# A change to a kernel

A Trainium2 kernel in raw Bass. Each change is traced through the code before it is run; then its result is given, and at the end why.

## The inputs

The reference program's inputs, by name, type and shape:

~~~text
x: float32 [64, 128, 256]
ctx_1024: float32 [64, 128, 256]
L0_xattn_igate_w: float32 [4, 768]
L0_xattn_igate_b: float32 [4]
L0_xattn_fgate_w: float32 [4, 768]
L0_xattn_fgate_b: float32 [4]
L0_xattn_out_w: float32 [256]
L0_ffn_weight: float32 [256, 256]
L1_xattn_Wq: float32 [256, 256]
L1_xattn_Wkv: float32 [256, 512]
L1_ffn_w_gate: float32 [1024, 256]
L1_ffn_w_up: float32 [1024, 256]
L1_ffn_w_down: float32 [256, 1024]
~~~

## The kernel

This version passes the check below. Parts that the changes do not touch are left out, as marked.

~~~python
from contextlib import ExitStack
import concourse.bass as bass
from concourse import mybir
P = 128
B = 64
E = 256
NH = 4
DH = E // NH
EC = E // P
GB = 4
NG = B // GB
INNER = 1024
IC = INNER // P
AUG = DH + 1
VG = E + 2 * NH + NH
BANKS = 8
LN_EPS = 1e-5
NORM_EPS = 1e-8
Q_EPS = 1e-5
ROUND = 12582912.0
ALU = mybir.AluOpType
ACT = mybir.ActivationFunctionType
AX = mybir.AxisListType
# ... lines 24 to 26 left out
AHEAD = {"TQ", "TT", "VG", "GA", "MB"}
def uses(*stages):
    per = {"TT": 2, "GA": 1, "MB": 1}
    return [(s, i) for s in stages for i in range(per.get(s, GB))]
STAGES = ("QK", "DX", "TQ", "U", "TT", "T1", "F0", "VG", "T2", "SC", "GA", "WT", "MB", "O")
FIRST = uses(*[s for s in STAGES if s in AHEAD])
BODY = uses(*STAGES)
LAST = uses(*[s for s in STAGES if s not in AHEAD])
ROUNDS = len(BODY) // BANKS
assert len(BODY) % BANKS == 0 and len(FIRST) <= 2 * BANKS
class Banks:
    def __init__(self, order, start, before):
        count = [sum(1 for i in range(start) if i % BANKS == k) for k in range(BANKS)]
        self.at = {}
        for i, use in enumerate(order):
            k = (start + i) % BANKS
            count[k] += 1
            self.at[use] = (k, count[k] + before)
    def __call__(self, stage, i=0):
        return self.at[(stage, i)]
def build(nc, x, ctx_in, ig_w, ig_b, fg_w, fg_b, out_w, w0, wq, wkv, w_gate, w_up, w_down, out):
    with ExitStack() as ctx:
        def sb(name, shape, dt=F32):
            return ctx.enter_context(nc.sbuf_tensor(name, shape, dt))
        def sem(name):
            return ctx.enter_context(nc.semaphore(name))
        ps = [ctx.enter_context(nc.psum_tensor(f"bank{k}", [P, 512], F32)) for k in range(BANKS)]
# ... lines 54 to 56 left out
        before = sb("before", [P, P])
# ... lines 58 to 62 left out
        magic = sb("magic", [P, 1])
        WX = sb("WX", [P, EC, VG])
        WGQ = sb("WGQ", [P, EC, 2 * NH])
        gate_bias = sb("gate_bias", [P, 2 * NH])
        GT = sb("GT", [P, EC, E])
        W0T = sb("W0T", [P, EC, E], F16)
        WGU = sb("WGU", [P, EC, 2, INNER], BF16)
        WD = sb("WD", [P, IC, E], BF16)
        head_scale = sb("head_scale", [P, E])
        mean_abs = sb("mean_abs", [P, 4])
# ... lines 73 to 82 left out
        xg = sb("xg", [P, 2, GB, E])
        cg = sb("cg", [P, 2, GB, E])
# ... lines 85 to 105 left out
        D = sb("D", [P, GB, NH, P])
        C = sb("C", [P, GB, NH, P])
# ... lines 108 to 168 left out
        am_ready = sem("am_ready")
        sstep = sem("sstep")
        spl_ready = sem("spl_ready")
        m_ready = sem("m_ready")
        thr_ready = sem("thr_ready")
        maxed = sem("maxed")
        exped = sem("exped")
        inved = sem("inved")
        FB = 4
        fx = xg
        fst = sb("fst", [P, FB, 6])
        fmv = sb("fmv", [P, FB, 2])
        fve = sb("fve", [P, FB])
        frs = sb("frs", [P, FB])
        fn = qn
        famax = sb("famax", [P, FB])
        fainv = sb("fainv", [P, FB])
        fscale = sb("fscale", [P, FB])
        fs127 = sb("fs127", [P, FB])
        fback = sb("fback", [P, 2, FB, 2])
        fr = hh
        fq = sb("fq", [P, 2, FB, E], BF16)
        fqT = sb("fqT", [P, 2, EC, P], BF16)
        fsil = D[:, :, :, :].rearrange("p b h s -> p (b h s)").rearrange("p (i k n) -> p i k n", i=2, k=2)
        fh = raw[:, :, :].rearrange("p r n -> p (r n)").rearrange("p (i n) -> p i n", i=2)
        fhr = wtmp[:, :, :].rearrange("p r n -> p (r n)").rearrange("p (i n) -> p i n", i=2)
        fhq = sb("fhq", [P, 2, INNER], BF16)
        fhT = sb("fhT", [P, 2, INNER], BF16)
        hmax = sb("hmax", [P, FB])
        hinv = sb("hinv", [P, FB])
        hscale = sb("hscale", [P, FB])
        hback = sb("hback", [P, FB])
        fo = [x3, x1]
        f_in = [sem(f"f_in{p}") for p in range(2)]
        f_out = sem("f_out")
        f_st = sem("f_st")
        f_mv = sem("f_mv")
        f_ve = sem("f_ve")
        f_rs = sem("f_rs")
        f_n = sem("f_n")
        f_am = sem("f_am")
        f_sc = sem("f_sc")
        f_r = sem("f_r")
        f_q = sem("f_q")
        f_sil = sem("f_sil")
        f_g = sem("f_g")
        f_h = sem("f_h")
        f_hm = sem("f_hm")
        f_hs = sem("f_hs")
        f_hr = sem("f_hr")
        f_hq = sem("f_hq")
        fsc1 = sem("fsc1")
        fsc2 = sem("fsc2")
# ... lines 222 to 224 left out
        held = {"dve": sem("held_dve"), "pool": sem("held_pool")}
        def hold(name, eng, semaphore, value):
            eng.wait_ge(semaphore, value)
            eng.sem_inc(held[name], 1)
        block = ctx.enter_context(nc.Block())
        def grp(t, g):
            return t[bass.ds(g * GB, GB), :, :].rearrange("b s e -> s b e")
        def schedule(eng, turn):
            first = Banks(FIRST, 0, 0)
            turn(first, None, 0, 0)
            with eng.Fori(0, NG // 2 - 1) as j:
                for p in range(2):
                    g = 2 * j + p
                    turn(Banks(BODY, len(FIRST), g * ROUNDS), g, g + 1, p)
            turn(Banks(BODY, len(FIRST), (NG - 2) * ROUNDS), NG - 2, NG - 1, 0)
            turn(Banks(LAST, len(FIRST), (NG - 1) * ROUNDS), NG - 1, None, 1)
        def feed_forward(eng, turn):
            turn(0, 0, True, False)
            with eng.Fori(0, NG // 2 - 1) as j:
                for p in range(2):
                    turn(2 * j + p + 1, 1 - p, False, False)
            turn(NG - 1, 1, False, True)
        @block.sync
        def _(sp):
            sp.dma_start(grow[0:NH, :], ig_w).then_inc(wload[0], 16)
            sp.dma_start(grow[NH:2 * NH, :], fg_w).then_inc(wload[0], 16)
            sp.dma_start(brow[:, 0:NH], ig_b.rearrange("(o n) -> o n", o=1)).then_inc(wload[0], 16)
            sp.dma_start(brow[:, NH:], fg_b.rearrange("(o n) -> o n", o=1)).then_inc(wload[0], 16)
            sp.dma_start(orow[:, :], out_w.rearrange("(o n) -> o n", o=1)).then_inc(wload[0], 16)
            sp.dma_start(WX[:, :, 0:E], wkv[:, E:].rearrange("(c p) n -> p c n", p=P)).then_inc(wload[0], 16)
            sp.dma_start(raw[:, 0:2, :], wq.rearrange("(c p) n -> p c n", p=P)).then_inc(wload[1], 16)
            sp.dma_start(raw[:, 2:4, :], wkv[:, 0:E].rearrange("(c p) n -> p c n", p=P)).then_inc(wload[1], 16)
            sp.dma_start(raw[:, 4:6, :], w0.rearrange("(c p) n -> p c n", p=P)).then_inc(wload[2], 16)
            sp.dma_start(xg[:, 0, :, :], grp(x, 0)).then_inc(x_in[0], 16)
            sp.dma_start(cg[:, 0, :, :], grp(ctx_in, 0)).then_inc(c_in[0], 16)
            sp.wait_ge(wpe, 4)
            sp.wait_ge(tern, 1)
            sp.dma_start(raw[:, :, :], w_gate.rearrange("(c p) n -> p c n", p=P)).then_inc(wload[3], 16)
            sp.wait_ge(tern, 2)
            sp.dma_start(raw[:, :, :], w_up.rearrange("(c p) n -> p c n", p=P)).then_inc(wload[4], 16)
            sp.wait_ge(tern, 3)
            sp.dma_start(raw[:, :, :].rearrange("p (c k) n -> p c (k n)", c=2),
                         w_down.rearrange("(c p) n -> p c n", p=P)).then_inc(wload[5], 16)
            def load(g, p):
                if True:
                    sp.wait_ge(x3_ready, GB * g - GB)
                sp.dma_start(xg[:, p, :, :], grp(x, g)).then_inc(x_in[p], 16)
                sp.dma_start(cg[:, p, :, :], grp(ctx_in, g)).then_inc(c_in[p], 16)
            def store(g):
                sp.wait_ge(x3_ready, GB * g + GB)
                sp.dma_start(grp(out, g), x3[:, :, :]).then_inc(x_out, 16)
            sp.dma_start(xg[:, 1, :, :], grp(x, 1)).then_inc(x_in[1], 16)
            sp.dma_start(cg[:, 1, :, :], grp(ctx_in, 1)).then_inc(c_in[1], 16)
            with sp.Fori(0, NG // 2 - 1) as j:
                for p in range(2):
                    g = 2 * j + p
                    sp.wait_ge(x3_ready, GB * g + GB)
                    sp.dma_start(grp(out, g), x3[:, :, :]).then_inc(x_out, 16)
                    sp.dma_start(xg[:, p, :, :], grp(x, g + 2)).then_inc(x_in[p], 16)
                    sp.dma_start(cg[:, p, :, :], grp(ctx_in, g + 2)).then_inc(c_in[p], 16)
            store(NG - 2)
            store(NG - 1)
            sp.wait_ge(x_out, 16 * NG)
            for g in range(2):
                sp.dma_start(fx[:, g, :, :], grp(out, g)).then_inc(f_in[g], 16)
            def turn(g, p, more):
                sp.wait_ge(fclear[7], FB * g + FB + 1)
                sp.dma_start(grp(out, g), fo[p][:, :, :]).then_inc(f_out, 16)
                if more:
                    sp.dma_start(fx[:, p, :, :], grp(out, g + 2)).then_inc(f_in[p], 16)
            turn(0, 0, True)
            with sp.Fori(0, NG // 2 - 2) as j:
                for p in range(2):
                    turn(2 * j + p + 1, 1 - p, True)
            turn(NG - 3, 1, True)
            turn(NG - 2, 0, False)
            turn(NG - 1, 1, False)
            sp.wait_ge(f_out, 16 * NG)
        @block.tensor
        def _(pe):
            pe.wait_ge(consts, 1)
            pe.wait_ge(wprep, 1)
            for c in range(EC):
                pe.transpose(ps[0][:, 8 * c:8 * c + 8], grow[:, c * P:(c + 1) * P], ident[0:8, 0:8])
                mm = pe.transpose(ps[0][:, 16 + 8 * c:24 + 8 * c], gsum[:, c * P:(c + 1) * P], ident[0:8, 0:8])
            mm.then_inc(wpe, 1)
            pe.matmul(ps[1][:, 0:8], ones[0:1, :], brow[:, :], start=True, stop=True)
            pe.matmul(ps[1][:, 128:128 + E], ones[0:1, :], orow[:, :], start=True, stop=True).then_inc(wpe, 1)
            pe.wait_ge(wload[1], 32)
            for w in range(2):
                for r in range(EC):
                    for c in range(EC):
                        mm = pe.transpose(ps[2 + w][:, c * E + r * P:c * E + (r + 1) * P],
                                          raw[:, 2 * w + r, c * P:(c + 1) * P], ident[:, :])
                mm.then_inc(wpe, 1)
            pe.wait_ge(wcopy, 4)
            for f in range(EC):
                for c in range(EC):
                    mm = pe.matmul(ps[4][:, f * E:(f + 1) * E], wtmp[:, 2 + c, f * P:(f + 1) * P],
                                   wtmp[:, c, :], start=(c == 0), stop=(c == EC - 1))
            mm.then_inc(wpe, 1)
            def ternary(n, rows, cols):
                pe.wait_ge(wprep, 2 + n)
                pe.matmul(ps[5][:, n:n + 1], ones[:, :], part_abs[:, n:n + 1],
                          start=True, stop=True).then_inc(wpe, 1)
                pe.wait_ge(tern, n + 1)
                pb = [ps[6][:, :].bitcast(BF16), ps[7][:, :].bitcast(BF16)]
# ... lines 332 to 345 left out
            pe.wait_ge(ready, 3)
            def turn(bank, g, n, par):
                q = (1 - par) if g is not None else 0
                def open_(stage, i=0):
                    k, value = bank(stage, i)
                    pe.wait_ge(clear[k], value)
                    return ps[k]
                def shut(mm, stage, i=0):
                    mm.then_inc(full[bank(stage, i)[0]], 1)
                def moved(stage, i=0):
                    k, value = bank(stage, i)
                    pe.wait_ge(clear[k], value + 1)
# ... lines 358 to 477 left out
            psh = [ps[k][:, :].bitcast(BF16) for k in range(BANKS)]
            def quant_t(i, s, p):
                pe.wait_ge(f_q, i + 1)
                pe.wait_ge(fclear[bTq], i + 1)
                for c in range(EC):
                    mm = pe.transpose(psh[bTq][:, c * P:(c + 1) * P], fq[:, p, s % FB, c * P:(c + 1) * P], ident_h[:, :])
                mm.then_inc(ffull[bTq], 1)
            def gate_up(i, s):
                pe.wait_ge(fclear[bTq], i + 2)
                for half in range(2):
                    for which, k in ((0, bG[half]), (1, bU[half])):
                        pe.wait_ge(fclear[k], i + 1)
                        for c in range(EC):
                            mm = pe.matmul(ps[k][:, :], fqT[:, s % 2, c, :],
                                           WGU[:, c, which, half * 512:(half + 1) * 512],
                                           start=(c == 0), stop=(c == EC - 1))
                        mm.then_inc(ffull[k], 1)
            def down(i, s):
                pe.wait_ge(f_hq, i + 1)
                for half in range(2):
                    k = bH[half]
                    pe.wait_ge(fclear[k], i + 1)
                    for c in range(4):
                        cc = 4 * half + c
                        mm = pe.transpose(psh[k][:, c * P:(c + 1) * P], fhq[:, s % 2, cc * P:(cc + 1) * P], ident_h[:, :])
                    mm.then_inc(ffull[k], 1)
                pe.wait_ge(fclear[bO], i + 1)
                for cc in range(IC):
                    if cc % 4 == 0:
                        pe.wait_ge(fclear[bH[cc // 4]], i + 2)
                    mm = pe.matmul(ps[bO][:, 0:E], fhT[:, s % 2, cc * P:(cc + 1) * P], WD[:, cc, :],
                                   start=(cc == 0), stop=(cc == IC - 1))
                mm.then_inc(ffull[bO], 1)
            quant_t(0, 0, 0)
            def ffn_turn(g, p, first, last):
                for s in range(FB):
                    i = FB * g + s
                    gate_up(i, s)
                    if s < FB - 1:
                        quant_t(i + 1, s + 1, p)
                    elif not last:
                        quant_t(i + 1, 0, 1 - p)
                    if s or not first:
                        down(i - 1, s + 3)
            feed_forward(pe, ffn_turn)
            down(B - 1, 3)
        @block.scalar
        def _(act):
            act.wait_ge(wpe, 1)
            for c in range(EC):
                act.activation(WGQ[:, c, :], ps[0][:, 8 * c:8 * c + 8], ACT.Copy, scale=8.0)
                a = act.activation(WX[:, c, E:E + 8], ps[0][:, 16 + 8 * c:24 + 8 * c], ACT.Copy)
            a.then_inc(wcopy, 1)
            act.wait_ge(wpe, 2)
            act.activation(gate_bias[:, :], ps[1][:, 0:8], ACT.Copy)
            act.activation(head_scale[:, :], ps[1][:, 128:128 + E], ACT.Copy, bias=1.0).then_inc(wcopy, 1)
            for w in range(2):
                act.wait_ge(wpe, 3 + w)
                act.activation(wtmp[:, 2 * w:2 * w + 2, :], ps[2 + w][:, :].rearrange("p (c n) -> p c n", c=2),
                               ACT.Copy).then_inc(wcopy, 1)
            act.wait_ge(wpe, 5)
            act.activation(GT[:, :, :], ps[4][:, :].rearrange("p (c n) -> p c n", c=2), ACT.Copy,
                           scale=1.0 / 16.0).then_inc(wcopy, 1)
            pb = [ps[6][:, :].bitcast(BF16), ps[7][:, :].bitcast(BF16)]
            pe_count = 5
            for n, cols in enumerate((2, 2, 2, 8)):
                pe_count += 1
                for c in range(cols):
                    pe_count += 1
                    act.wait_ge(wpe, pe_count)
                    dst = (W0T[:, c, :] if n == 0 else WGU[:, c, n - 1, :] if n < 3 else WD[:, c, :])
                    act.activation(dst, pb[c % 2][:, 0:(E if n in (0, 3) else INNER)], ACT.Copy).then_inc(wcopy, 1)
            act.wait_ge(wcopy, 19)
            act.sem_inc(ready, 1)
            def turn(bank, g, n, par):
                q = (1 - par) if g is not None else 0
                def filled(stage, i=0):
                    k, value = bank(stage, i)
                    act.wait_ge(full[k], value)
                    return ps[k], clear[k]
                for stage in STAGES:
# ... lines 559 to 597 left out
                    if stage == "T2":
                        for b in range(GB):
                            o, done = filled("T2", b)
                            act.activation(x2T[:, b, :], o[:, 0:E], ACT.Copy).then_inc(done, 1)
                        if n is not None:
                            act.wait_ge(gstep, 4 * n + 3)
                            act.activation(gexp[:, :, :], gabs[:, :, :], ACT.Exp, scale=-1.0).then_inc(g_exp, 1)
                            act.wait_ge(g_exp, n + 1)
                            act.activation(glog[:, :, :], gexp[:, :, :], ACT.Ln, bias=1.0).then_inc(g_log, 1)
                    if stage == "VG" and g is None:
                        act.wait_ge(gstep, 4 * n + 3)
                        act.activation(gexp[:, :, :], gabs[:, :, :], ACT.Exp, scale=-1.0).then_inc(g_exp, 1)
                        act.wait_ge(g_exp, n + 1)
                        act.activation(glog[:, :, :], gexp[:, :, :], ACT.Ln, bias=1.0).then_inc(g_log, 1)
                    if stage == "SC":
                        for b in range(GB):
                            o, done = filled("SC", b)
                            act.wait_ge(maxed, GB * g + b + 1)
                            act.activation(ew[:, b, :], o[:, 0:P], ACT.Exp, bias=negmax[:, b:b + 1],
                                           accum_out=esum[:, b:b + 1]).then_inc(done, 1)
            schedule(act, turn)
            act.sem_inc(phase1, 1)
            act.wait_ge(phase1, 2)
            def fin(k, i):
                act.wait_ge(ffull[k], i + 1)
            def ffn_a(i, s, p):
                fin(0, i)
                act.activation(fqT[:, s % 2, :, :], ps[0][:, :].bitcast(BF16)[:, 0:E].rearrange("p (c t) -> p c t", c=EC),
                               ACT.Copy).then_inc(fclear[0], 1)
                for half in range(2):
                    k = 1 + 2 * half
                    fin(k, i)
                    act.activation(fsil[:, s % 2, half, :], ps[k][:, :], ACT.Silu,
                                   scale=fback[:, p, s % FB, 0:1]).then_inc(fclear[k], 1)
            def ffn_b(i, s):
                act.wait_ge(f_hs, i + 1)
                act.activation(fhr[:, s % 2, :], fh[:, s % 2, :], ACT.Identity, scale=hscale[:, s % FB:s % FB + 1],
                               bias=magic[:, 0:1]).then_inc(f_hr, 1)
                for half in range(2):
                    k = 5 + half
                    fin(k, i)
                    act.activation(fhT[:, s % 2, half * 512:(half + 1) * 512], ps[k][:, :].bitcast(BF16)[:, 0:512],
                                   ACT.Copy).then_inc(fclear[k], 1)
            def ffn_turn(g, p, first, last):
                for s in range(FB):
                    ffn_a(FB * g + s, s, p)
                    if s or not first:
                        ffn_b(FB * g + s - 1, s + 3)
            feed_forward(act, ffn_turn)
            ffn_b(B - 1, 3)
        @block.gpsimd
        def _(pool):
            pool.memset(ident[:, :], 0.0)
            pool.memset(below[:, :], -1.0)
            pool.memset(ident_h[:, :], 0.0)
            pool.memset(upto[:, :], 1.0)
            pool.memset(before[:, :], 1.0)
            pool.memset(minus_half[:, :], -0.5)
            pool.memset(magic[:, :], ROUND)
            pool.memset(ones[:, :], 1.0)
            pool.memset(pick[:, :, :], 0.0)
# ... lines 659 to 663 left out
            for c in range(EC):
                last = pool.memset(WX[:, c, E + 2 * NH:VG], 0.0)
            last.then_inc(sel0, 1)
            pool.wait_ge(sel0, 1)
            pool.memset(below[0:32, 0:1], 0.0)
            pool.memset(below[0:64, 1:2], 0.0).then_inc(sel0, 1)
            pool.wait_ge(sel0, 2)
            for c in range(EC):
                for k in range(2):
                    last = pool.memset(WX[k * DH:(k + 1) * DH, c, E + 2 * NH + 2 * c + k:E + 2 * NH + 2 * c + k + 1],
                                       1.0 / DH)
            last.then_inc(sel0, 1)
            pool.wait_ge(sel0, 3)
            n = 3
# ... lines 678 to 692 left out
            def power(i, group):
                pool.wait_ge(veps[i], group + 1)
                pool.tensor_tensor(rs[i][:, :], ve[i][:, :], minus_half[:, 0:GB], ALU.pow).then_inc(rstd[i], 1)
            def turn(bank, g, n, par):
                q = (1 - par) if g is not None else 0
                if n is not None:
                    power(0, n)
                if g is not None:
                    for b in range(GB):
                        k, value = bank("DX", b)
                        hold("pool", pool, clear[k], value + 1)
                        pool.affine_select(out=D[:, b, :, :], in_=D[:, b, :, :], compare_op=ALU.is_ge, fill=0.0,
                                           base=0, pattern=[[0, NH], [1, P]],
                                           channel_multiplier=-1).then_inc(d_cut, 1)
                    pool.wait_ge(h_var, g + 1)
                    pool.tensor_tensor(hr[:, :], hv[:, :], minus_half[:, :], ALU.pow).then_inc(h_rstd, 1)
                    power(1, g)
                if n is not None:
                    for b in range(GB):
                        k, value = bank("VG", b)
                        pool.wait_ge(clear[k], value + 1)
                        mean = vg[q][:, b, E + 2 * NH:VG].unsqueeze(2).broadcast_to([P, NH, DH])
                        pool.tensor_tensor(vaug[q][:, b, :, 0:DH], cg[:, q, b, :].rearrange("p (h d) -> p h d", h=NH),
                                           mean, ALU.subtract).then_inc(vaug_ready, 1)
                if g is not None:
                    power(2, g)
                if n is not None:
                    hold("pool", pool, am_ready, n + 1)
                    pool.tensor_copy(hi_b[:, :, :], am[:, :, :]).then_inc(sstep, 1)
                    source, part, rest = am, hi_b, r1
                    for k in range(2):
                        hold("pool", pool, sstep, 6 * n + 3 * k + 1)
                        pool.tensor_scalar(rest[:, :, :], part[:, :, :], below[0:96, k:k + 1], None,
                                           ALU.mult).then_inc(sstep, 1)
                        pool.wait_ge(sstep, 6 * n + 3 * k + 2)
                        pool.tensor_tensor(rest[:, :, :], rest[:, :, :], source[:, :, :], ALU.add).then_inc(sstep, 1)
                        hold("pool", pool, sstep, 6 * n + 3 * k + 3)
                        if k == 0:
                            pool.tensor_copy(mid_b[:, :, :], r1[:, :, :]).then_inc(sstep, 1)
                            source, part, rest = r1, mid_b, r2
                    pool.tensor_copy(spl[q][:, :, :], r2[:, :, :]).then_inc(spl_ready, 1)
            schedule(pool, turn)
            def ffn_pow(g):
                pool.wait_ge(f_ve, g + 1)
                pool.tensor_tensor(frs[:, :], fve[:, :], minus_half[:, 0:FB], ALU.pow).then_inc(f_rs, 1)
            def ffn_round(i, s):
                hold("pool", pool, f_hr, i + 1)
                pool.tensor_scalar(fhq[:, s % 2, :], fhr[:, s % 2, :], ROUND, None, ALU.subtract).then_inc(f_hq, 1)
            ffn_pow(0)
            def ffn_turn(g, p, first, last):
                for s in range(FB):
                    if s or not first:
                        ffn_round(FB * g + s - 1, s + 3)
                    if s == 0 and not last:
                        ffn_pow(g + 1)
            feed_forward(pool, ffn_turn)
            ffn_round(B - 1, 3)
        @block.vector
        def _(dve):
            dve.wait_ge(wload[0], 96)
            dve.tensor_tensor(gsum[:, :], grow[:, E:2 * E], grow[:, 2 * E:3 * E], ALU.add).then_inc(wprep, 1)
            chain = [0]
            def link(ins):
                chain[0] += 1
                ins.then_inc(hstep, 1)
                dve.wait_ge(hstep, chain[0])
            pe_count = 5
            for n, (rows, count) in enumerate(((2, E * E), (8, INNER * E), (8, INNER * E), (8, INNER * E))):
                off = 4 if n == 0 else 0
                w = raw[:, off:off + rows, :]
# ... lines 763 to 768 left out
                dve.tensor_reduce(part_abs[:, n:n + 1], w, AX.XY, ALU.add,
                                  apply_absolute_value=True).then_inc(wprep, 1)
                pe_count += 1
                dve.wait_ge(wpe, pe_count)
                link(dve.tensor_scalar(mean_abs[:, n:n + 1], ps[5][:, n:n + 1], 1.0 / count, Q_EPS, ALU.mult, ALU.max))
                link(dve.reciprocal(mean_inv[:, n:n + 1], mean_abs[:, n:n + 1]))
                link(dve.tensor_scalar(t, w, mean_inv[:, n:n + 1], ROUND, ALU.mult, ALU.add))
                link(dve.tensor_scalar(t, t, ROUND, 1.0, ALU.subtract, ALU.min))
# ... lines 777 to 784 left out
            def statistics(i, src, group):
                for b in range(GB):
                    dve.bn_stats(st[i][:, b, :], src[:, b, :]).then_inc(stats[i], 1)
                hold("dve", dve, stats[i], GB * group + GB)
                for b in range(GB):
                    dve.bn_aggr(mv[i][:, b, :], st[i][:, b, :]).then_inc(aggr[i], 1)
                dve.wait_ge(aggr[i], GB * group + GB)
                dve.tensor_scalar(ve[i][:, :], mv[i][:, :, 1], LN_EPS, 64.0 if i == 0 else 1.0,
                                  ALU.add, ALU.mult).then_inc(veps[i], 1)
            def normalise(i, dst, src, group, done):
                dve.wait_ge(rstd[i], group + 1)
                for b in range(GB):
                    dve.tensor_scalar(dst[:, b, :], src[:, b, :], mv[i][:, b, 0:1], rs[i][:, b:b + 1],
                                      ALU.subtract, ALU.mult).then_inc(done, 1)
            def turn(bank, g, n, par):
                q = (1 - par) if g is not None else 0
                def filled(stage, i=0):
                    k, value = bank(stage, i)
                    dve.wait_ge(full[k], value)
                    return ps[k], clear[k]
# ... lines 805 to 808 left out
                if g is not None:
# ... lines 810 to 852 left out
                    for b in range(GB):
                        k, value = bank("T1", b)
                        dve.wait_ge(hi_ready, GB * g + b + 1)
                        dve.tensor_tensor(nlo[:, b, :], ps[k][:, 0:E], nhi[:, b, :],
                                          ALU.subtract).then_inc(clear[k], 1)
                    for b in range(GB):
                        o, done = filled("F0", b)
# ... lines 860 to 865 left out
                if n is not None:
# ... lines 867 to 876 left out
                    dve.tensor_copy(igr[:, :, 0:16].rearrange("p k (b h) -> p k b h", b=GB),
                                    gates[:, :, 0:NH].unsqueeze(1).broadcast_to(rep)).then_inc(g_ready, 1)
                    dve.tensor_scalar(gneg[:, :, :], gneg[:, :, :], 0.0, None, ALU.max).then_inc(gstep, 1)
                    dve.wait_ge(gstep, 4 * n + 4)
                    dve.wait_ge(g_log, n + 1)
                    dve.tensor_tensor(nlf[:, :, 0:16].rearrange("p k (b h) -> p k b h", b=GB),
                                      gneg[:, :, :].unsqueeze(1).broadcast_to(rep),
                                      glog[:, :, :].unsqueeze(1).broadcast_to(rep), ALU.add).then_inc(g_ready, 1)
                if g is not None:
                    for b in range(GB):
                        k, value = bank("SC", b)
                        dve.wait_ge(full[k], value)
                        dve.tensor_reduce(negmax[:, b:b + 1], ps[k][:, 0:P], AX.X, ALU.max,
                                          negate=True).then_inc(maxed, 1)
                if n is not None:
                    k, value = bank("GA")
# ... lines 893 to 895 left out
                    dve.wait_ge(am_ready, n + 1)
                    dve.tensor_tensor(mT[:, :], ncs[0:16, :], am[0:16, 1, :], ALU.subtract).then_inc(m_ready, 1)
                if g is not None:
                    for b in range(GB):
                        o, done = filled("WT", b)
                        dve.tensor_copy(ewT[:, b, :], o[:, 0:P]).then_inc(done, 1)
                    dve.reciprocal(einv[:, :], esum[:, :]).then_inc(inved, 1)
                    dve.wait_ge(inved, g + 1)
                    if not isinstance(g, int) or g > 0:
                        dve.wait_ge(x_out, 16 * g)
                    for b in range(GB):
                        o, done = filled("O", b)
                        dve.scalar_tensor_tensor(out=x3[:, b, :], in0=o[:, 0:E], scalar=einv[:, b:b + 1],
                                                 in1=x2[:, b, :], op0=ALU.mult, op1=ALU.add).then_inc(done, 1)
                    k, value = bank("O", GB - 1)
                    dve.wait_ge(clear[k], value + 1)
                    dve.sem_inc(x3_ready, GB)
            schedule(dve, turn)
            dve.sem_inc(phase1, 1)
            def ffn_norm(g, p, step):
                if step == 0:
                    dve.wait_ge(f_in[p], 8 * (g - p) + 16)
                    for b in range(FB):
                        dve.bn_stats(fst[:, b, :], fx[:, p, b, :]).then_inc(f_st, 1)
                    hold("dve", dve, f_st, GB * g + GB)
                    for b in range(FB):
                        dve.bn_aggr(fmv[:, b, :], fst[:, b, :]).then_inc(f_mv, 1)
                    dve.wait_ge(f_mv, GB * g + GB)
                    dve.tensor_scalar(fve[:, :], fmv[:, :, 1], LN_EPS, None, ALU.add).then_inc(f_ve, 1)
                if step == 1:
                    dve.wait_ge(f_rs, g + 1)
                    for b in range(FB):
                        dve.tensor_scalar(fn[:, b, :], fx[:, p, b, :], fmv[:, b, 0:1], frs[:, b:b + 1],
                                          ALU.subtract, ALU.mult).then_inc(f_n, 1)
                    dve.wait_ge(f_n, GB * g + GB)
                    dve.tensor_reduce(famax[:, :], fn[:, :, :], AX.X, ALU.max,
                                      apply_absolute_value=True).then_inc(f_am, 1)
                if step == 2:
                    dve.wait_ge(f_am, g + 1)
                    dve.tensor_scalar(fscale[:, :], famax[:, :], Q_EPS, None, ALU.max).then_inc(f_sc, 1)
                    dve.wait_ge(f_sc, 3 * g + 1)
                    dve.reciprocal(fainv[:, :], fscale[:, :]).then_inc(f_sc, 1)
                    dve.tensor_scalar(fback[:, p, :, 0], fscale[:, :], mean_abs[:, 1:2], 1.0 / 127.0,
                                      ALU.mult, ALU.mult)
                    dve.tensor_scalar(fback[:, p, :, 1], fscale[:, :], mean_abs[:, 2:3], 1.0 / 127.0,
                                      ALU.mult, ALU.mult).then_inc(fsc1, 1)
                    dve.wait_ge(f_sc, 3 * g + 2)
                    dve.tensor_scalar(fs127[:, :], fainv[:, :], 127.0, None, ALU.mult).then_inc(f_sc, 1)
                    dve.wait_ge(f_sc, 3 * g + 3)
                    for b in range(FB):
                        dve.tensor_scalar(fr[:, b, :], fn[:, b, :], fs127[:, b:b + 1], ROUND,
                                          ALU.mult, ALU.add).then_inc(f_r, 1)
                    dve.wait_ge(fsc1, g + 1)
                    for b in range(FB):
                        dve.wait_ge(f_r, GB * g + b + 1)
                        dve.tensor_scalar(fq[:, p, b, :], fr[:, b, :], ROUND, None, ALU.subtract).then_inc(f_q, 1)
            def ffn_mul(i, s, p):
                for half in range(2):
                    k = 2 + 2 * half
                    dve.wait_ge(ffull[k], i + 1)
                    dve.wait_ge(fclear[k - 1], i + 2)
                    ins = dve.scalar_tensor_tensor(out=fh[:, s % 2, half * 512:(half + 1) * 512], in0=ps[k][:, :],
                                             scalar=fback[:, p, s % FB, 1:2], in1=fsil[:, s % 2, half, :],
                                             op0=ALU.mult, op1=ALU.mult)
                    ins.then_inc(fclear[k], 1)
                dve.wait_ge(fclear[4], i + 2)
                dve.tensor_reduce(hmax[:, s % FB:s % FB + 1], fh[:, s % 2, :], AX.X, ALU.max,
                                  apply_absolute_value=True).then_inc(f_hm, 1)
                dve.wait_ge(f_hm, i + 1)
                dve.tensor_scalar(hback[:, s % FB:s % FB + 1], hmax[:, s % FB:s % FB + 1], Q_EPS, None,
                                  ALU.max).then_inc(fsc2, 1)
                dve.wait_ge(fsc2, 3 * i + 1)
                dve.reciprocal(hinv[:, s % FB:s % FB + 1], hback[:, s % FB:s % FB + 1]).then_inc(fsc2, 1)
                dve.wait_ge(fsc2, 3 * i + 2)
                dve.tensor_scalar(hscale[:, s % FB:s % FB + 1], hinv[:, s % FB:s % FB + 1], 127.0, None,
                                  ALU.mult).then_inc(f_hs, 1)
                dve.tensor_scalar(hmax[:, s % FB:s % FB + 1], hback[:, s % FB:s % FB + 1], down_scale[:, 0:1], None,
                                  ALU.mult).then_inc(fsc2, 1)
            def ffn_out(i, s, g, p):
                if s % FB == 0 and (not isinstance(g, int) or g > 1):
                    dve.wait_ge(f_out, 16 * g - 16)
                dve.wait_ge(ffull[7], i + 1)
                dve.wait_ge(fsc2, 3 * i + 3)
                dve.scalar_tensor_tensor(out=fo[p][:, s % FB, :], in0=ps[7][:, 0:E],
                                         scalar=hmax[:, s % FB:s % FB + 1], in1=fx[:, p, s % FB, :],
                                         op0=ALU.mult, op1=ALU.add).then_inc(fclear[7], 1)
            for step in range(3):
                ffn_norm(0, 0, step)
            def ffn_turn(g, p, first, last):
                for s in range(FB):
                    i = FB * g + s
                    ffn_mul(i, s, p)
                    if s:
                        ffn_out(i - 1, s - 1, g, p)
                    elif not first:
                        ffn_out(i - 1, FB - 1, g - 1, 1 - p)
                    if s < 3 and not last:
                        ffn_norm(g + 1, 1 - p, s)
            feed_forward(dve, ffn_turn)
            ffn_out(B - 1, 3, NG - 1, 1)
_INS = ['x', 'ctx_1024', 'L0_xattn_igate_w', 'L0_xattn_igate_b', 'L0_xattn_fgate_w', 'L0_xattn_fgate_b',
        'L0_xattn_out_w', 'L0_ffn_weight', 'L1_xattn_Wq', 'L1_xattn_Wkv', 'L1_ffn_w_gate', 'L1_ffn_w_up',
        'L1_ffn_w_down']
_OUTS = [((64, 128, 256), 'float32')]
def kernel(**inputs):
    import numpy as _np
    import concourse.bacc as _bacc
    from concourse import mybir as _mybir
    from concourse.bass_utils import run_bass_kernel_spmd as _run
    nc = _bacc.Bacc("TRN2", target_bir_lowering=False, num_devices=1)
    arrays, args = {}, []
    for name in _INS:
        a = _np.ascontiguousarray(inputs[name])
        arrays[f"in_{name}_dram"] = a
        args.append(nc.dram_tensor(f"in_{name}_dram", a.shape, _mybir.dt.from_np(a.dtype), kind="ExternalInput").ap())
    for i, (shape, dtype) in enumerate(_OUTS):
        dt = _mybir.dt.from_np(_np.dtype(dtype))
        args.append(nc.dram_tensor(f"out_{i}_dram", shape, dt, kind="ExternalOutput").ap())
# ... lines 1014 to 1017 left out
~~~

## The check

Each version is built for the chip and then run in the instruction-level simulator with its race detector on. The run must end, and the outputs must be finite and agree with the reference within bounds. A version can fail by a data race, a semaphore race, a deadlock, NaN or inf, wrong values, a read of memory that it has not written, or a refusal by the build. The simulator fills memory that was never written with NaN and refuses most reads of bytes that still belong to an earlier tile. The race detector takes semaphore waits and drains, with what follows from them, as order. Queue order serves between TensorE's matmuls and transposes, except in the row-tile case below; on another engine it does not order a compute instruction's write after an earlier compute instruction's read, whatever the distance. It also counts as data races, when nothing orders them, two engines on one PSUM bank and 32-partition quadrant, reads included; two matmuls from different row tiles of one tiling mode into one bank and quadrant; and two Pool instructions in which different Q7 cores both read or both write the same 16 partitions, the cores being counted from each operand's start partition. A wait on an engine's compute instruction covers its earlier compute instructions. Most reads of SBUF or PSUM bytes last written under another tensor's name are refused, padding included.

## Change 1, to the kernel above

~~~diff
--- before.py
+++ after.py
@@ -175,7 +175,7 @@
         exped = sem("exped")
         inved = sem("inved")
         FB = 4
-        fx = xg
+        fx = [xg[:, 0, :, :], xg[:, 1, :, :], cg[:, 0, :, :], cg[:, 1, :, :]]
         fst = sb("fst", [P, FB, 6])
         fmv = sb("fmv", [P, FB, 2])
         fve = sb("fve", [P, FB])
@@ -199,7 +199,7 @@
         hscale = sb("hscale", [P, FB])
         hback = sb("hback", [P, FB])
         fo = [x3, x1]
-        f_in = [sem(f"f_in{p}") for p in range(2)]
+        f_in = [sem(f"f_in{p}") for p in range(4)]
         f_out = sem("f_out")
         f_st = sem("f_st")
         f_mv = sem("f_mv")
@@ -240,10 +240,11 @@
             turn(Banks(LAST, len(FIRST), (NG - 1) * ROUNDS), NG - 1, None, 1)
         def feed_forward(eng, turn):
             turn(0, 0, True, False)
-            with eng.Fori(0, NG // 2 - 1) as j:
-                for p in range(2):
-                    turn(2 * j + p + 1, 1 - p, False, False)
-            turn(NG - 1, 1, False, True)
+            with eng.Fori(0, NG // 4 - 1) as j:
+                for p in range(4):
+                    turn(4 * j + p + 1, (p + 1) % 4, False, False)
+            for g in range(NG - 3, NG):
+                turn(g, g % 4, False, g == NG - 1)
         @block.sync
         def _(sp):
             sp.dma_start(grow[0:NH, :], ig_w).then_inc(wload[0], 16)
@@ -285,20 +286,15 @@
             store(NG - 2)
             store(NG - 1)
             sp.wait_ge(x_out, 16 * NG)
-            for g in range(2):
-                sp.dma_start(fx[:, g, :, :], grp(out, g)).then_inc(f_in[g], 16)
-            def turn(g, p, more):
+            for g in range(4):
+                sp.dma_start(fx[g], grp(out, g)).then_inc(f_in[g], 16)
+            def turn(g, p, first, last):
+                if not first and not (isinstance(g, int) and g + 3 >= NG):
+                    q = (p + 3) % 4
+                    sp.dma_start(fx[q], grp(out, g + 3)).then_inc(f_in[q], 16)
                 sp.wait_ge(fclear[7], FB * g + FB + 1)
-                sp.dma_start(grp(out, g), fo[p][:, :, :]).then_inc(f_out, 16)
-                if more:
-                    sp.dma_start(fx[:, p, :, :], grp(out, g + 2)).then_inc(f_in[p], 16)
-            turn(0, 0, True)
-            with sp.Fori(0, NG // 2 - 2) as j:
-                for p in range(2):
-                    turn(2 * j + p + 1, 1 - p, True)
-            turn(NG - 3, 1, True)
-            turn(NG - 2, 0, False)
-            turn(NG - 1, 1, False)
+                sp.dma_start(grp(out, g), fo[p % 2][:, :, :]).then_inc(f_out, 16)
+            feed_forward(sp, turn)
             sp.wait_ge(f_out, 16 * NG)
         @block.tensor
         def _(pe):
@@ -514,12 +510,13 @@
                     i = FB * g + s
                     gate_up(i, s)
                     if s < FB - 1:
-                        quant_t(i + 1, s + 1, p)
+                        quant_t(i + 1, s + 1, p % 2)
                     elif not last:
-                        quant_t(i + 1, 0, 1 - p)
-                    if s or not first:
-                        down(i - 1, s + 3)
+                        quant_t(i + 1, 0, 1 - p % 2)
+                    if s > 1 or not first:
+                        down(i - 2, s + 2)
             feed_forward(pe, ffn_turn)
+            down(B - 2, 2)
             down(B - 1, 3)
         @block.scalar
         def _(act):
@@ -618,33 +615,43 @@
             schedule(act, turn)
             act.sem_inc(phase1, 1)
             act.wait_ge(phase1, 2)
-            def fin(k, i):
+            def filled2(k, i):
                 act.wait_ge(ffull[k], i + 1)
-            def ffn_a(i, s, p):
-                fin(0, i)
+            def quantised_t(i, s):
+                filled2(0, i)
                 act.activation(fqT[:, s % 2, :, :], ps[0][:, :].bitcast(BF16)[:, 0:E].rearrange("p (c t) -> p c t", c=EC),
                                ACT.Copy).then_inc(fclear[0], 1)
+            def silu(i, s, p):
                 for half in range(2):
                     k = 1 + 2 * half
-                    fin(k, i)
+                    filled2(k, i)
                     act.activation(fsil[:, s % 2, half, :], ps[k][:, :], ACT.Silu,
                                    scale=fback[:, p, s % FB, 0:1]).then_inc(fclear[k], 1)
-            def ffn_b(i, s):
+            def scale_product(i, s):
                 act.wait_ge(f_hs, i + 1)
                 act.activation(fhr[:, s % 2, :], fh[:, s % 2, :], ACT.Identity, scale=hscale[:, s % FB:s % FB + 1],
                                bias=magic[:, 0:1]).then_inc(f_hr, 1)
+            def product_t(i, s):
                 for half in range(2):
                     k = 5 + half
-                    fin(k, i)
+                    filled2(k, i)
                     act.activation(fhT[:, s % 2, half * 512:(half + 1) * 512], ps[k][:, :].bitcast(BF16)[:, 0:512],
                                    ACT.Copy).then_inc(fclear[k], 1)
+            quantised_t(0, 0)
             def ffn_turn(g, p, first, last):
                 for s in range(FB):
-                    ffn_a(FB * g + s, s, p)
+                    i = FB * g + s
+                    silu(i, s, p % 2)
                     if s or not first:
-                        ffn_b(FB * g + s - 1, s + 3)
+                        scale_product(i - 1, s + 3)
+                    if s < FB - 1 or not last:
+                        quantised_t(i + 1, s + 1)
+                    if s > 1 or not first:
+                        product_t(i - 2, s + 2)
             feed_forward(act, ffn_turn)
-            ffn_b(B - 1, 3)
+            scale_product(B - 1, 3)
+            product_t(B - 2, 2)
+            product_t(B - 1, 3)
         @block.gpsimd
         def _(pool):
             pool.memset(ident[:, :], 0.0)
@@ -736,15 +743,24 @@
                 pool.wait_ge(f_ve, g + 1)
                 pool.tensor_tensor(frs[:, :], fve[:, :], minus_half[:, 0:FB], ALU.pow).then_inc(f_rs, 1)
             def ffn_round(i, s):
-                hold("pool", pool, f_hr, i + 1)
-                pool.tensor_scalar(fhq[:, s % 2, :], fhr[:, s % 2, :], ROUND, None, ALU.subtract).then_inc(f_hq, 1)
+                pool.wait_ge(f_hr, i + 1)
+                pool.tensor_tensor(fhq[:, s % 2, :], fhr[:, s % 2, :], magic[:, 0:1].broadcast_to([P, INNER]),
+                                   ALU.subtract).then_inc(f_hq, 1)
+            def ffn_round_x(g, p):
+                for b in range(FB):
+                    pool.wait_ge(f_r, FB * g + b + 1)
+                    pool.tensor_tensor(fq[:, p, b, :], fr[:, b, :], magic[:, 0:1].broadcast_to([P, E]),
+                                       ALU.subtract).then_inc(f_q, 1)
             ffn_pow(0)
+            ffn_round_x(0, 0)
             def ffn_turn(g, p, first, last):
                 for s in range(FB):
                     if s or not first:
                         ffn_round(FB * g + s - 1, s + 3)
                     if s == 0 and not last:
                         ffn_pow(g + 1)
+                    if s == 3 and not last:
+                        ffn_round_x(g + 1, 1 - p % 2)
             feed_forward(pool, ffn_turn)
             ffn_round(B - 1, 3)
         @block.vector
@@ -914,9 +930,9 @@
             dve.sem_inc(phase1, 1)
             def ffn_norm(g, p, step):
                 if step == 0:
-                    dve.wait_ge(f_in[p], 8 * (g - p) + 16)
+                    dve.wait_ge(f_in[p], 4 * (g - p) + 16)
                     for b in range(FB):
-                        dve.bn_stats(fst[:, b, :], fx[:, p, b, :]).then_inc(f_st, 1)
+                        dve.bn_stats(fst[:, b, :], fx[p][:, b, :]).then_inc(f_st, 1)
                     hold("dve", dve, f_st, GB * g + GB)
                     for b in range(FB):
                         dve.bn_aggr(fmv[:, b, :], fst[:, b, :]).then_inc(f_mv, 1)
@@ -925,7 +941,7 @@
                 if step == 1:
                     dve.wait_ge(f_rs, g + 1)
                     for b in range(FB):
-                        dve.tensor_scalar(fn[:, b, :], fx[:, p, b, :], fmv[:, b, 0:1], frs[:, b:b + 1],
+                        dve.tensor_scalar(fn[:, b, :], fx[p][:, b, :], fmv[:, b, 0:1], frs[:, b:b + 1],
                                           ALU.subtract, ALU.mult).then_inc(f_n, 1)
                     dve.wait_ge(f_n, GB * g + GB)
                     dve.tensor_reduce(famax[:, :], fn[:, :, :], AX.X, ALU.max,
@@ -935,9 +951,9 @@
                     dve.tensor_scalar(fscale[:, :], famax[:, :], Q_EPS, None, ALU.max).then_inc(f_sc, 1)
                     dve.wait_ge(f_sc, 3 * g + 1)
                     dve.reciprocal(fainv[:, :], fscale[:, :]).then_inc(f_sc, 1)
-                    dve.tensor_scalar(fback[:, p, :, 0], fscale[:, :], mean_abs[:, 1:2], 1.0 / 127.0,
+                    dve.tensor_scalar(fback[:, p % 2, :, 0], fscale[:, :], mean_abs[:, 1:2], 1.0 / 127.0,
                                       ALU.mult, ALU.mult)
-                    dve.tensor_scalar(fback[:, p, :, 1], fscale[:, :], mean_abs[:, 2:3], 1.0 / 127.0,
+                    dve.tensor_scalar(fback[:, p % 2, :, 1], fscale[:, :], mean_abs[:, 2:3], 1.0 / 127.0,
                                       ALU.mult, ALU.mult).then_inc(fsc1, 1)
                     dve.wait_ge(f_sc, 3 * g + 2)
                     dve.tensor_scalar(fs127[:, :], fainv[:, :], 127.0, None, ALU.mult).then_inc(f_sc, 1)
@@ -946,9 +962,6 @@
                         dve.tensor_scalar(fr[:, b, :], fn[:, b, :], fs127[:, b:b + 1], ROUND,
                                           ALU.mult, ALU.add).then_inc(f_r, 1)
                     dve.wait_ge(fsc1, g + 1)
-                    for b in range(FB):
-                        dve.wait_ge(f_r, GB * g + b + 1)
-                        dve.tensor_scalar(fq[:, p, b, :], fr[:, b, :], ROUND, None, ALU.subtract).then_inc(f_q, 1)
             def ffn_mul(i, s, p):
                 for half in range(2):
                     k = 2 + 2 * half
@@ -976,23 +989,24 @@
                     dve.wait_ge(f_out, 16 * g - 16)
                 dve.wait_ge(ffull[7], i + 1)
                 dve.wait_ge(fsc2, 3 * i + 3)
-                dve.scalar_tensor_tensor(out=fo[p][:, s % FB, :], in0=ps[7][:, 0:E],
-                                         scalar=hmax[:, s % FB:s % FB + 1], in1=fx[:, p, s % FB, :],
+                dve.scalar_tensor_tensor(out=fo[p % 2][:, s % FB, :], in0=ps[7][:, 0:E],
+                                         scalar=hmax[:, s % FB:s % FB + 1], in1=fx[p][:, s % FB, :],
                                          op0=ALU.mult, op1=ALU.add).then_inc(fclear[7], 1)
             for step in range(3):
                 ffn_norm(0, 0, step)
             def ffn_turn(g, p, first, last):
                 for s in range(FB):
                     i = FB * g + s
-                    ffn_mul(i, s, p)
-                    if s:
-                        ffn_out(i - 1, s - 1, g, p)
+                    ffn_mul(i, s, p % 2)
+                    if s > 1:
+                        ffn_out(i - 2, s - 2, g, p)
                     elif not first:
-                        ffn_out(i - 1, FB - 1, g - 1, 1 - p)
+                        ffn_out(i - 2, s + 2, g - 1, (p - 1) % 4)
                     if s < 3 and not last:
-                        ffn_norm(g + 1, 1 - p, s)
+                        ffn_norm(g + 1, (p + 1) % 4, s)
             feed_forward(dve, ffn_turn)
-            ffn_out(B - 1, 3, NG - 1, 1)
+            ffn_out(B - 2, 2, NG - 1, 3)
+            ffn_out(B - 1, 3, NG - 1, 3)
 _INS = ['x', 'ctx_1024', 'L0_xattn_igate_w', 'L0_xattn_igate_b', 'L0_xattn_fgate_w', 'L0_xattn_fgate_b',
         'L0_xattn_out_w', 'L0_ffn_weight', 'L1_xattn_Wq', 'L1_xattn_Wkv', 'L1_ffn_w_gate', 'L1_ffn_w_up',
         'L1_ffn_w_down']
~~~

### Trace

1. Hunks in order.
 - `fx` becomes four slices of `xg` and `cg`; `f_in` becomes four semaphores.
 - `feed_forward` has NG=16: turn 0, a Fori of 3 trips by 4, then groups 13, 14, 15, with p = g%4.
 - Sync prefetches four groups, then group g+3 from turn g.
 - TensorE lags `down` by two tokens.
 - ScalarE is split into `silu`, `scale_product`, `quantised_t`, `product_t`.
 - Pool: `ffn_round` becomes tensor_tensor with a broadcast `magic`; new `ffn_round_x` writes `fq` from `fr`.
 - VectorE: `f_in` wait constant 4, `fq` block removed, parity p%2, `ffn_out` lags two.

2. Loop coverage. Fori j=0,1,2 with `4 * j + p + 1` gives 1..12, with slots 1,2,3,0. The tail gives 13,14,15 in slots 1,2,3. All 16 groups are covered once. Token counts stay at 64.

3. Sync loads. Turn g loads g+3 into `(p + 3) % 4`: g=1 loads 4 in slot 0, g=5 loads 8 in slot 0, g=12 loads 15 in slot 3. Turns 13..15 skip. The VectorE wait is `4 * (g - p) + 16`: g=0 gives 16, g=4 gives 32, g=14 in slot 2 gives 64, matching loads 2, 6, 10, 14. Can a load overwrite a slot still read? Turn g-1 waited for `fclear[7]` at 4(g-1)+5 = 4g+1. TensorE's first demand of 1 implies an initial count of 1, so 4g+1 means outs 0..4g-1 are done. The last read of slot (g-1)%4 is `in1=fx[p][:, s % FB, :]` of token 4g-1. Closed by that wait.

4. Does `cg` still have phase-one readers? Sync passes `sp.wait_ge(x_out, 16 * NG)` first. The Pool reads of `cg` feed `vaug_ready`, whose matmuls feed x3 and then the stores. The other `cg` uses are in left-out lines; the old reload of `cg` for g+2 hung on `x3_ready` alone, and `x_out` is stronger. `xg` and `cg` keep their own names, so no alias read arises. In DRAM, loads of group g+3 and the store of group g touch different rows.

5. Output buffer. `ffn_out(i - 2, s - 2, g, p)` at s=2 has index 0 and waits `16 * g - 16`, the stores 0..g-2, before rewriting `fo[p % 2]`. In the loop g=1 waits for 0; g=13 waits for 192. At s=0,1 the call uses index 2,3, group g-1 and slot (p-1)%4, whose parity is the opposite one. The issue of store g-1 still precedes out(4g) or races it exactly as the two-slot code allowed; neither the increments nor the waits on `f_out` changed.

6. `fh` has two slots and `ffn_out` used to protect it. VectorE now runs mul(i+1), out(i-1), mul(i+2). Is the write of mul(i+2) ordered after ScalarE's read in scale_product(i)? mul(i+2) first waits `fclear[k - 1]` at i+4, which is silu(i+2). ScalarE issues scale_product(i) in turn i+1, ahead of silu(i+2), and a wait on an engine's compute instruction covers its earlier compute instructions. Closed for half 0 and half 1.

7. `fsil`: silu(i+2) waits `ffull[1]` at i+3. TensorE got there after gate_up(i+1) waited `fclear[2]` and `fclear[4]` at i+2, so mul(i) has read both halves. `hscale` and `hmax` have four slots. For `hscale`, out(i+1) before mul(i+4) goes through `f_hq` at i+2. For `hmax`, VectorE's own wait on `fclear[4]` in mul(i+4) covers out(i). The out(i) read of `hmax` waits `fsc2` at 3i+3, all three increments of token i.

8. `fhr`: scale_product(i+2) runs in ScalarE turn i+3. Turn i+2 ended with product_t(i), whose `ffull[5]` wait needs transposes made after `f_hq` at i+1, so Pool's read is complete. `fhq`: Pool round(i+2) waits `f_hr` at i+3, later than product_t(i), which saw both transposes of token i. `fhT`: product_t(i+2) waits for the transposes of down(i+2), which cover the matmuls of down(i). `fqT`: quantised_t(i+1) waits for quant_t(i+1), issued after gate_up(i), so gate_up(i-1) has finished with that parity.

9. New Pool work. `fr` is written by VectorE in step 2 and read by Pool under `pool.wait_ge(f_r, FB * g + b + 1)`. Rewriting for g+1: VectorE's step 1 waited `f_rs` at g+2, and pow(g+1) follows round_x(g) on Pool. round_x(0) is before pow(1). Closed by `dve.wait_ge(f_rs, g + 1)`.
 `fq[p]` for group g+1 overwrites group g-1. Pool had waited `f_hr` at 4g+3, after silu(4g+3), hence after gate_up(4g+3) and the earlier quant_t reads.

10. `fback` now reaches ScalarE through `f_r`, Pool, `f_q`, TensorE and `ffull`. Both `fback` writes precede the `fr` instructions on VectorE, so the `f_r` wait covers them. VectorE's own read keeps `dve.wait_ge(fsc1, g + 1)`. The removed `f_r` waits protected only the removed reads; later self-waits on `f_st` and `f_n` cover `fs127` and `fn` before rewriting. `fback` for g+1 replaces g-1, whose last silu precedes silu(4g+2), already waited.

11. Operands. `magic` is filled by a Pool memset before the `sel0` wait that covers it. Both inputs and outputs are in SBUF, starting at partition 0, so each core stays on its own partitions. Stride-0 in1 resembles the existing `mean` broadcast. Values after subtraction are integers near ±127, exact in BF16. The Trainium skill places Pool completion on a semaphore, and each consumer waits `f_q` or `f_hq`.

12. Deadlock, middle turn i. gate_up(i) needs quantised_t(i), at ScalarE turn i-1 after scale_product(i-2), which needs mul(i-2). quant_t(i+1) precedes down(i-2). down(i-2) needs round(i-2), from ScalarE turn i-1, and then product_t(i-2), in turn i behind silu(i), scale_product(i-1) and quantised_t(i+1); these need only gate_up(i), mul(i-1) and quant_t(i+1), all earlier.
 Group boundary: at i=4g+3, quant_t(4g+4) needs round_x(g+1), behind round(4g+2), behind silu(4g+3) and mul(4g+2). Step 2 of VectorE follows out(4g), whose down ran in TensorE turn 4g+2. No cycle.

13. Ends. Start: quantised_t(0) precedes silu(0), and `ffn_round_x(0, 0)` supplies `f_q` for quant_t(0). Finish: scale_product(63) runs before product_t(62), then 63. TensorE does down(62), down(63); bank 5 for down(62) needs 63 = 1 + products 0..61. VectorE ends with outs 62 and 63, slot 3, and Sync's last `fclear[7]` wait is 61+4 = 65 for g=15.

14. Weighing. Index, count and buffer checks all close on printed lines. The riskiest new access is the `fh` rewrite with two tokens of lag, closed by the `fclear[k - 1]` wait at i+2 in `ffn_mul`. Second is `fr` crossing to Pool, closed by `f_rs`. The left-out bank constants and initial `fclear` counts are unchanged. The forecast is a pass.

Verdict before the run: it passes the check (chance of passing: 88 in 100).

### Result

The version failed with a semaphore race.

~~~text
SemaphoreRace: DVE (I-5371) waits for semaphore $180 f_out >= 16, which can be met by SP (I-133) (incremented it to 16) and also by SP (I-161) (incremented it to 32): on hardware the wait may pass after either.
~~~

## Trying a fix

VectorE's `dve.wait_ge(f_out, 16 * g - 16)` asks for 16 at g=2, meaning store 0. Sync issues store 1 after `fclear[7]` reaches 9, that is after out(7), while VectorE may still be before out(8) and its wait. Nothing orders store 1's increment (to 32) after that wait or after store 0's increment. Previously load g followed store g-2, and norm(g) waited for it before out(4g-1) released store g-1; that likely gave the order. Change 1's line loading `grp(out, g + 3)` now precedes store g, so norm(g+1), the latest before out(4g-1), reaches only store g-3. The repair must order each store after all earlier stores' completion. A Sync wait at the single printed issue covers every group; weakening VectorE's wait would expose `fo`.

~~~diff
--- before.py
+++ after.py
@@ -293,4 +293,6 @@
                     q = (p + 3) % 4
                     sp.dma_start(fx[q], grp(out, g + 3)).then_inc(f_in[q], 16)
+                if not first:
+                    sp.wait_ge(f_out, 16 * g)
                 sp.wait_ge(fclear[7], FB * g + FB + 1)
                 sp.dma_start(grp(out, g), fo[p % 2][:, :, :]).then_inc(f_out, 16)
~~~

Before store g exactly g stores have been issued, so Sync's wait at 16*g counts all of them and no other. Store g-1 then follows the increments that VectorE's wait counts. The prefetch of g+3 stays ahead of the wait. No cycle arises, since finished stores depend on nothing later. The remaining risk is a second fault hidden by the first, perhaps in the Pool instructions or left-out lines; the other buffer orders appear sound. Chance of passing: 87 in 100.

The patched version passed the check.

The run confirms that no store is left that can wrongly meet VectorE's wait; the patched version was not run on a chip. The patch cures the fault and keeps the four-slot prefetch. It gives up the overlap of consecutive stores that change 1 allowed, and Sync also holds the next turn's load until earlier stores land. Ordering each store after all earlier ones is not the only repair, as the try's "must" suggests: VectorE's wait for stores 0 to g-2 could instead be moved ahead of out(4g-1), which releases store g-1, so that store g-1 follows the wait; no run tested that.

## Why change 1 failed

For a wait for at least a count, an increment it did not count that could meet it in place of a counted one must follow the wait or the increments it counted. The Trainium skill's DMA page agrees: two DMAs in flight on one semaphore can fill each other's count. The old load behind each store, with VectorE's `f_in` wait, likely protected these lines. A chip could overwrite `fo[0]` while store 0 still reads it (not run).

The trace in hindsight. Step 5 went wrong. It wrote that the store "precedes out(4g) or races it exactly as the two-slot code allowed; neither the increments nor the waits on `f_out` changed". The unchanged text of the wait was taken for unchanged order. Step 3 recounted the new load positions only for buffer reuse and `f_in` totals, without asking which stores each load had covered. Listing Sync's sequence (loads 0 to 3, store 0, load 4, store 1) beside VectorE's outs and waits would have shown two stores outstanding on one counter. Step 14's claim that every count closes falls with step 5.

To carry over. When prefetch loads move ahead of stores on a DMA queue, list for each wait on a shared store semaphore which later stores may be issued before the wait has passed and before the counted stores have landed. A load's completion wait may have been what ordered them.
